# Vision-transformer tower with windowed attention, full attention and a gated feed-forward block

A Trainium2 kernel in raw Bass, and a series of changes to it. Each change is traced through the code, then its result is given.

The kernel runs window attention, a QKV projection, full attention over 3136 tokens with eight heads, and a gated feed-forward block, one stage after another. In `full_attention` the work is 8 phases (an image and four heads) of 7 halves, each half taking 448 queries through 100 scores: PE writes scores to `ps_s`, ACT exponentiates them into `prob`, PE weighs values into `ps_o`, and Pool adds tiles whose totals PE gathers in `ps_d`. Between the scores of one half, PE also fills `ps_m` with one of the seven `slots` of a phase's 714 `entries`, which find row maxima, mostly those of the coming half; DVE reduces them, PE transposes the negated maxima at each "turn", and SP copies them into the last row of `queries`. Counting semaphores order everything: `m_ready` and `m_used` pass `ps_m` banks, `s_ready` and `exp_done` pass `ps_s` banks, and `q_in`, `k_in` and `shift_in` count DMA arrivals in steps of 16. DVE also copies `ps_o` out and takes reciprocals of `den` in eight pieces, which Pool multiplies in.

## The inputs

The reference program's inputs, by name, type and shape:

~~~text
x: float32 [4, 256, 56, 56]
L0_tok_w1: float32 [768, 256]
L0_tok_b1: float32 [768]
L0_tok_w2: float32 [256, 256]
L0_tok_b2: float32 [256]
L0_tok_pos_emb: float32 [7, 7]
L0_attn_qkv_w: float32 [256, 768]
L0_attn_qkv_b: float32 [768]
L0_attn_proj_w: float32 [256, 256]
L0_attn_proj_b: float32 [256]
L0_attn_rpb_table: float32 [127, 8]
L0_ffn_attention_mask: float32 [8, 1, 1, 4096]
L0_ffn_wr: float32 [256, 1]
L0_ffn_br: float32 [1]
L0_ffn_w1: float32 [256, 1024]
L0_ffn_b1: float32 [1024]
L0_ffn_w2: float32 [1024, 256]
L0_ffn_b2: float32 [256]
~~~

## The kernel

This version passes the check below. Parts that the changes do not touch are left out, as marked.

~~~python
from contextlib import ExitStack
import concourse.bass as bass
from concourse import mybir
ALU = mybir.AluOpType
ACT = mybir.ActivationFunctionType
AX = mybir.AxisListType
F32 = mybir.dt.float32
F32R = mybir.dt.float32r
B = 4
C = 256
CT = C // 128
SIDE = 56
N = SIDE * SIDE
NH = 8
DH = C // NH
WS = 4
GROUP = SIDE // 2 * WS
UNIT = 2 * GROUP
UNITS = B * N // UNIT
HALFROW = SIDE // 2
CH = 448
CHUNKS = B * N // CH
PER_IMAGE = N // CH
QT = 112
NQ = CH // QT
G = 2
HG = NH // G
FIRST = 64
KT = 1 + (N - FIRST) // 128
SLOTS = 5
STACK = 3 * DH
HID = 4 * C
HT = HID // 128
KEEP = max(1, N // 2) - 1
REL = 127
NEG = -1.0e30
EPS = 1e-5
def view(dram, offset, dims):
    return bass.AP(dram.tensor, offset, dims)
ONE = 1
def start_counts(nc, sems, more=None):
    with nc.Block() as block:
        @block.vector
        def _(dve):
            for s in sems:
                dve.sem_inc(s, ONE)
            for s, uses in (more or {}).items():
                dve.sem_inc(s, uses)
def setup_tables(nc, d):
    with ExitStack() as ctx:
        sb = lambda n, s, t=F32: ctx.enter_context(nc.sbuf_tensor(n, s, t))
        sem = lambda n: ctx.enter_context(nc.semaphore(n))
# ... lines 53 to 66 left out
        def _(sp):
# ... lines 68 to 82 left out
            for v in (1, 3):
                for off in (half * GROUP, half):
                    for part in (0, 28):
                        sp.dma_start(table(v, off + part * GROUP, [[GROUP, 28], [1, 28]]), d.negs).then_inc(masked, 16)
                        sp.dma_start(table(v, off + part * GROUP + 28, [[GROUP, 28], [1, 28]]),
                                     d.negs).then_inc(masked, 16)
# ... lines 89 to 98 left out
        def _(act):
            act.dma_start(rel[:, :], d.rpb).then_inc(rel_in, 16)
            act.wait_ge(edge_set, 1)
            act.dma_start(view(d.skew, 0, [[128 * 257, NH], [257, 128], [1, 255]]),
                          edge[:, :].unsqueeze(1).broadcast_to([NH, 128, 255])).then_inc(skewed, 16)
            act.wait_ge(skewed, 16)
            act.dma_start(corner[:, :, :], view(d.skew, 127, [[256, 128], [128 * 257, NH], [1, 128]])
                          ).then_inc(corner_in, 16)
            act.wait_ge(hi_set, 1)
            act.wait_ge(lo_set, 1)
            for g in range(G):
                act.dma_start(d.corner[g, :, 0], corner_hi[:, g * HG:(g + 1) * HG, :].bitcast(F32)).then_inc(corner_out, 16)
                act.dma_start(d.corner[g, :, 1], corner_lo[:, g * HG:(g + 1) * HG, :].bitcast(F32)).then_inc(corner_out, 16)
            act.wait_ge(corner_out, 16 * 2 * G)
        @block.vector
        def _(dve):
            nc.vector.memset(neg[:, :, :], NEG).then_inc(neg_set, 1)
            nc.vector.memset(edge[:, :], 0.0).then_inc(edge_zero, 1)
            dve.wait_ge(rel_in, 16)
            dve.wait_ge(edge_zero, 1)
            nc.vector.tensor_scalar(edge[:, 0:REL], rel[:, :], rel[:, REL - 1:REL], None,
                                    ALU.subtract).then_inc(edge_set, 1)
            dve.wait_ge(corner_in, 16)
            nc.vector.tensor_copy(corner_hi[:, :, :], corner[:, :, :]).then_inc(hi_set, 1)
            dve.wait_ge(hi_set, 1)
            nc.vector.tensor_tensor(corner_lo[:, :, :], corner[:, :, :], corner_hi[:, :, :].bitcast(F32),
                                    ALU.subtract).then_inc(lo_set, 1)
def window_attention(nc, d):
    with ExitStack() as ctx:
        sb = lambda n, s, t=F32: ctx.enter_context(nc.sbuf_tensor(n, s, t))
        ps = lambda n, s: ctx.enter_context(nc.psum_tensor(n, s, F32))
        sems = []
        def sem(name):
            sems.append(ctx.enter_context(nc.semaphore(name)))
            return sems[-1]
# ... lines 134 to 165 left out
        JOBS = 2 * CT + 2
        SCALE = 1.0 / float(DH) ** 0.5
        @block.sync
        def _(sp):
# ... lines 170 to 176 left out
            for u in range(2):
                sp.dma_start(xT[u][:, :, :], d.x[u]).then_inc(x_in[u], 16)
            def pair(m, last_row):
                sp.wait_ge(logit_ready, ONE + 4 * m)
                for half in range(2):
# ... lines 182 to 207 left out
        def _(pool):
            nc.gpsimd.memset(ident[:, :], 0.0).then_inc(id_zero, 1)
            pool.wait_ge(id_zero, ONE + 1)
            nc.gpsimd.affine_select(out=ident[:, :], in_=ident[:, :], compare_op=ALU.not_equal, fill=1.0, base=0,
                                    pattern=[[-1, 128]], channel_multiplier=1).then_inc(id_set, 1)
            nc.gpsimd.memset(ones[:, :], 1.0).then_inc(ones_set, 1)
            def shift(k, p):
                pool.wait_ge(top_ready, ONE + k + 1)
                nc.gpsimd.tensor_tensor(logit[p][:, :, :], logit[p][:, :, :],
                                        top[p][:, :].unsqueeze(2).broadcast_to([GROUP, NH, GROUP]),
                                        ALU.subtract).then_inc(shifted, 1)
            with pool.Fori(0, UNITS // 2) as m:
                for k in range(4):
                    shift(4 * m + k, k % 2)
        @block.tensor
        def _(pe):
# ... lines 224 to 237 left out
            def project_v(n, u, half):
# ... lines 239 to 243 left out
                mm.then_inc(qkv_ready, 1)
            def scores(n, u, half):
                k = 2 * n + half
                pe.wait_ge(logit_ready, ONE + k)
# ... lines 248 to 302 left out
        def _(dve):
            dve.wait_ge(consts_in, ONE + 16 * (3 + 2 * CT))
            def logits(n, u, half):
# ... lines 306 to 315 left out
                dve.wait_ge(logit_ready, ONE + k + 1)
                nc.vector.tensor_reduce(top[half][:, :], logit[half][:, :, :], AX.X, ALU.max).then_inc(top_ready, 1)
            def keep_v(n, u):
                for half in range(2):
# ... lines 320 to 393 left out
def project_qkv(nc, d):
    with ExitStack() as ctx:
        sb = lambda n, s, t=F32: ctx.enter_context(nc.sbuf_tensor(n, s, t))
        ps = lambda n, s: ctx.enter_context(nc.psum_tensor(n, s, F32))
        sems = []
        def sem(name):
            sems.append(ctx.enter_context(nc.semaphore(name)))
            return sems[-1]
# ... lines 402 to 437 left out
        QK = 2 * CT
        SCALE = float(DH) ** -0.5
        @block.sync
        def _(sp):
# ... lines 442 to 450 left out
            def stores(m):
                sp.wait_ge(h_kept, ONE + 2 * m + 2)
                sp.dma_start(d.h1[m], h1[:, :, :]).then_inc(h_out, 16)
                for job in range(QK):
                    sp.wait_ge(hi_ready, ONE + QK * m + job + 1)
                    sp.dma_start((d.q, d.k)[job // CT][job % CT, 0][:, bass.ds(m * CH, CH)], hi[job % 2][:, :].bitcast(F32)).then_inc(parts_out[job % 2], 16)
                    sp.wait_ge(lo_ready, ONE + QK * m + job + 1)
                    sp.dma_start((d.q, d.k)[job // CT][job % CT, 1][:, bass.ds(m * CH, CH)], lo[job % 2][:, :].bitcast(F32)).then_inc(parts_out[job % 2], 16)
                sp.wait_ge(v_kept, ONE + 2 * m + 2)
                sp.dma_start(d.v[m].rearrange("(i p) c -> p i c", p=QT), v[:, :, :]).then_inc(v_out, 16)
# ... lines 461 to 475 left out
        def _(pool):
            nc.gpsimd.memset(ident[:, :], 0.0).then_inc(id_zero, 1)
            pool.wait_ge(id_zero, ONE + 1)
            nc.gpsimd.affine_select(out=ident[:, :], in_=ident[:, :], compare_op=ALU.not_equal, fill=1.0, base=0,
                                    pattern=[[-1, 128]], channel_multiplier=1).then_inc(id_set, 1)
            nc.gpsimd.memset(minus_half[:, :], -0.5).then_inc(half_set, 1)
            pool.wait_ge(half_set, ONE + 1)
            def root(m):
                pool.wait_ge(veps_ready, ONE + m + 1)
                nc.gpsimd.tensor_tensor(rstd[:, :], veps[:, :], minus_half[:, :], ALU.pow).then_inc(rstd_ready, 1)
            def low(m, job):
                pool.wait_ge(hi_ready, ONE + QK * m + job + 1)
                pool.wait_ge(parts_out[job % 2], ONE + 32 * (QK // 2 * m + job // 2))
                nc.gpsimd.tensor_tensor(lo[job % 2][:, :], full[job % 2][:, :], hi[job % 2][:, :].bitcast(F32),
                                        ALU.subtract).then_inc(lo_ready, 1)
            root(0)
            with pool.Fori(0, CHUNKS - 1) as m:
                root(m + 1)
                for job in range(QK):
                    low(m, job)
            for job in range(QK):
                low(CHUNKS - 1, job)
# ... lines 498 to 597 left out
        def _(act):
            def keep_xT(m):
                act.wait_ge(v_ready, ONE + 2 * m)
                for c in range(CT):
                    act.wait_ge(xT_ready, ONE + CT * m + c + 1)
                    nc.scalar.activation(xnT[:, c, :], ps_x[:, c, 0:CH], ACT.Copy).then_inc(xT_kept, 1)
            def keep(m):
                for job in range(QK):
                    act.wait_ge(q_ready, ONE + QK * m + job + 1)
                    act.wait_ge(lo_ready, ONE + QK * m + job - job % 2)
                    nc.scalar.activation(full[job % 2][:, :], ps_q[:, job % 2, 0:CH], ACT.Identity,
                                         bias=bias_col[:, job:job + 1],
                                         scale=SCALE if job < CT else 1.0).then_inc(full_ready, 1)
            act.wait_ge(bias_set, ONE + 1)
            keep_xT(0)
            with act.Fori(0, CHUNKS - 1) as m:
                keep(m)
                keep_xT(m + 1)
            keep(CHUNKS - 1)
BLK = 128
AHEAD = 5 * BLK
PHASES = B * G
GROUP_BLOCKS = [range(-(-7 * s // 2), -(-7 * (s + 1) // 2)) for s in range(PER_IMAGE)]
TILE_BLOCK = [7 * s // 2 for s in range(PER_IMAGE)]
MAX_EACH = HG * PER_IMAGE
SPILLS = [10, 22, 10, 22, 10, 22, 16]
TURN_AFTER = 3
SUM_TILES = [(1, 2, 3, 4)] + [(t, t + 1, t + 2) for t in range(5, 23, 3)] + [(23, 24)]
def max_entries():
    entries, ends = [], []
    for s, blocks in enumerate(GROUP_BLOCKS):
        entries += [("max", s, blocks[0], j, c) for j in range(HG) for c in range(PER_IMAGE)]
        for p in range(2):
            entries += [("max", s, r, j, c) for r in blocks[1:] for j in (2 * p, 2 * p + 1) for c in range(PER_IMAGE)]
            entries.append(("turn", s, p))
    for e in [e for e in entries if e[0] == "turn"]:
        at = entries.index(e)
        entries.remove(e)
        entries.insert(min(len(entries), at + TURN_AFTER), e)
    maxes, need = 0, [MAX_EACH * (blocks[-1] + 1) + spill for blocks, spill in zip(GROUP_BLOCKS, SPILLS)]
    need[-1] -= SPILLS[-1]
    for n, e in enumerate(entries):
        maxes += e[0] == "max"
        if maxes == need[len(ends)] and (n + 1 == len(entries) or entries[n + 1][0] == "max"):
            ends.append(n + 1)
    begins = [SPILLS[-1]] + ends[:-1]
    slots = [[(e, 0) for e in range(a, z)] for a, z in zip(begins, ends)]
    slots[-1] += [(e, 1) for e in range(SPILLS[-1])]
    return entries, slots
def full_attention(nc, d):
    with ExitStack() as ctx:
        sb = lambda n, s, t=F32: ctx.enter_context(nc.sbuf_tensor(n, s, t))
        ps = lambda n, s: ctx.enter_context(nc.psum_tensor(n, s, F32))
        sems = []
        def sem(name):
            sems.append(ctx.enter_context(nc.semaphore(name)))
            return sems[-1]
        keys = [sb(f"keys{u}", [STACK + 1, HG, N], F32R) for u in range(2)]
        queries = [sb(f"queries{u}", [STACK + 1, HG, AHEAD], F32R) for u in range(2)]
        values = [sb(f"values{u}", [128, KT, HG * DH]) for u in range(2)]
        corner_hi = sb("corner_hi3", [128, HG, BLK], F32R)
        corner_lo = sb("corner_lo3", [128, HG, BLK], F32R)
        prob = sb("prob3", [128, SLOTS, HG, CH])
        tile_sum = [sb(f"tile_sum{i}", [128, HG, CH]) for i in range(2)]
        ident = sb("ident3", [128, 128])
        ident_r = sb("ident_r", [128, 128], F32R)
        ones = sb("ones3", [128, 2, DH])
        tops = sb("tops", [BLK, HG, 4, PER_IMAGE])
        shift = sb("shift", [BLK, 2, KT, 2])
        shift_rows = [sb(f"shift_rows{p}", [8, BLK], F32R) for p in range(2)]
        den = sb("den3", [128, CH])
        out = [sb(f"out{i}", [128, CH]) for i in range(2)]
        SB = 3
        MB = 3
        ps_s = ps("ps_s3", [128, SB, 512])
        ps_m = ps("ps_m", [128, MB, 512])
        ps_o = ps("ps_o", [128, 512])
        ps_d = ps("ps_d", [128, 512])
        s_ready, exp_done, tile_used, d_used, summed = (
            sem("s_ready3"), sem("exp_done"), sem("tile_used"), sem("d_used"), sem("summed"))
        m_ready, m_used, shift_ready = sem("m_ready"), sem("m_used"), sem("shift_ready")
        id_zero, id_set, idr_set, ones_set, rows_set, tops_set = (
            sem("id_zero3"), sem("id_set3"), sem("idr_set"), sem("ones_set3"), sem("rows_set"), sem("tops_set"))
        k_in = [[sem(f"k_in{u}_{j}") for j in range(HG)] for u in range(2)]
        v_in = [sem(f"v_in{u}") for u in range(2)]
        q_in = [[sem(f"q_in{v}_{pair}") for pair in range(2)] for v in range(2)]
        corner_in, ahead_in = sem("corner_in3"), sem("ahead_in")
        shift_in = [sem(f"shift_in{p}") for p in range(2)]
        o_kept, den_kept, recip_done, out_ready = sem("o_kept3"), sem("den_kept"), sem("recip_done"), sem("out_ready")
        out_out = [sem(f"out_out{u}") for u in range(2)]
        HALVES = PER_IMAGE * PHASES
        TILES = HG * KT
        SUMS = len(SUM_TILES)
        D_ITEMS = SUMS + 1
        BEHIND = SLOTS - 1
        RECIPS = 8
        NORMALIZE_AT = 21
        ROUND = G * PER_IMAGE
        entries, slots = max_entries()
        ENTRIES = len(entries)
        assert ENTRIES % MB == 0
        ADDS = [len(tiles) - 1 for tiles in SUM_TILES]
        ADDS_HALF = sum(ADDS)
        start_counts(nc, sems, {tile_used: BEHIND})
        block = ctx.enter_context(nc.Block())
        class Half:
            def __init__(self, n, k):
                q, r = divmod(k, ROUND)
                self.h = n * ROUND + k
                self.hm = r
                self.s = r % PER_IMAGE
                self.g = r // PER_IMAGE
                self.b = n + q
                self.p = n * G + (G * q + self.g)
                self.u = self.g
                self.v = r % 2
                self.has_before = not (n is FIRST_ROUND and k == 0)
                self.has_next = not (n is FIRST_ROUND and k == HALVES - 1)
        FIRST_ROUND = 0
        def halves(engine, half):
# ... lines 718 to 723 left out
        def after(x):
            n = Half(FIRST_ROUND, x.hm + 1)
            n.h = x.h + 1
            wraps = x.s == PER_IMAGE - 1
            n.p = x.p + int(wraps)
            n.b = x.b + int(wraps and x.g == 1)
            return n
        def last_phase(x):
            return isinstance(x.h, int) and x.h >= HALVES - PER_IMAGE
        def score_bank(hm, i):
            return (i + hm) % SB
        def bank_before(hm, i):
            if i >= SB:
                return i - SB + 1
            before = (hm - 1) % ROUND
            return max(k for k in range(TILES) if score_bank(before, k) == score_bank(hm, i)) + 1 - TILES
        def keys_of(t):
            return (0, FIRST) if t == 0 else (FIRST + 128 * (t - 1), 128)
        def entry_of_turn(s, p):
            return entries.index(("turn", s, p))
        def added(t):
            n = 0
            for tiles, adds in zip(SUM_TILES, ADDS):
                if t in tiles:
                    return n + max(1, tiles.index(t))
                n += adds
        @block.sync
        def _(sp):
            def load_keys(x, j):
                for row, part in ((0, 0), (DH, 1), (2 * DH, 0)):
                    sp.dma_start(keys[x.u][row:row + DH, j, :].bitcast(F32),
                                 d.k[x.g, part, j * DH:(j + 1) * DH, bass.ds(x.b * N, N)]).then_inc(k_in[x.u][j], 16)
            def load_values(x):
                cols = slice(x.g * HG * DH, (x.g + 1) * HG * DH)
                sp.dma_start(values[x.u][0:FIRST, 0, :], d.v_rows[x.b, 0:FIRST, cols]).then_inc(v_in[x.u], 16)
                sp.dma_start(values[x.u][:, 1:KT, :],
                             d.v_rows[x.b, FIRST:N, cols].rearrange("(t p) c -> p t c", p=128)).then_inc(v_in[x.u], 16)
            def load_queries(x):
                at = BLK * TILE_BLOCK[x.s]
                w = min(AHEAD, N - at)
                for pair in range(2):
                    rows = slice(2 * pair * DH, 2 * (pair + 1) * DH)
                    for row, part in ((0, 0), (DH, 0), (2 * DH, 1)):
                        sp.dma_start(queries[x.v][row:row + DH, 2 * pair:2 * pair + 2, 0:w].bitcast(F32),
                                     d.q[x.g, part, rows, bass.ds(x.b * N + at, w)].rearrange("(j d) n -> d j n", j=2)
                                     ).then_inc(q_in[x.v][pair], 16)
            def load_ahead(x):
                for row, part in ((0, 0), (DH, 0), (2 * DH, 1)):
                    sp.dma_start(queries[1 - x.v][row:row + DH, :, 4 * BLK:5 * BLK].bitcast(F32),
                                 d.q[x.g, part, :, bass.ds(x.b * N, BLK)].rearrange("(j d) n -> d j n", j=HG)
                                 ).then_inc(ahead_in, 16)
            def load_corner(x):
                sp.dma_start(corner_hi[:, :, :].bitcast(F32), d.corner[x.g, :, 0]).then_inc(corner_in, 16)
                sp.dma_start(corner_lo[:, :, :].bitcast(F32), d.corner[x.g, :, 1]).then_inc(corner_in, 16)
            def shifts(x, p):
                sp.wait_ge(m_used, ONE + ENTRIES * x.p + entry_of_turn(x.s, p) + 1)
                for j in range(2):
                    sp.dma_start(queries[x.v][STACK:STACK + 1, 2 * p + j, 0:4 * BLK].bitcast(F32),
                                 shift_rows[p][j:8:2, :].bitcast(F32)).then_inc(shift_in[p], 16)
            def store(x):
                sp.wait_ge(out_ready, ONE + x.h + 1)
                sp.dma_start(d.a2[G * PER_IMAGE * x.b + G * x.s + x.g], out[x.v][:, :]).then_inc(out_out[x.v], 16)
            def half(x):
                y = after(x)
                if x.has_next:
                    sp.wait_ge(s_ready, ONE + TILES * x.h)
                    load_queries(y)
                    if y.s == PER_IMAGE - 1 and not last_phase(y):
                        load_ahead(after(y))
                    more = not last_phase(x)
                    if more and x.s < HG:
                        load_keys(phase_after(x), x.s)
                    if more and x.s == 1:
                        load_corner(phase_after(x))
                    if more and x.s == HG:
                        load_values(phase_after(x))
                    shifts(y, 0)
                if x.has_before:
                    store(half_before(x))
                if x.has_next:
                    shifts(y, 1)
# ... lines 805 to 826 left out
        def _(pool):
# ... lines 828 to 838 left out
            def normalize(h, v):
                pool.wait_ge(recip_done, ONE + RECIPS * (h + 1))
                nc.gpsimd.tensor_tensor(out[v][:, :], out[v][:, :], den[:, :], ALU.mult).then_inc(out_ready, 1)
            def half(x):
                n = 0
                for k, tiles in enumerate(SUM_TILES):
                    if x.has_before or k > 1:
                        pool.wait_ge(d_used, ONE + x.h * D_ITEMS + (k if k > 1 else k - 1))
                    for before, t in zip(tiles, tiles[1:]):
                        pool.wait_ge(exp_done, ONE + x.h * TILES + HG * (t + 1))
                        left = prob[:, before % SLOTS, :, :]
                        if before != tiles[0]:
                            pool.wait_ge(summed, ONE + x.h * ADDS_HALF + n)
                            left = tile_sum[k % 2][:, :, :]
                        nc.gpsimd.tensor_tensor(tile_sum[k % 2][:, :, :], left, prob[:, t % SLOTS, :, :],
                                                ALU.add).then_inc(summed, 1)
                        n += 1
                        if t == NORMALIZE_AT and x.has_before:
                            normalize(x.h - 1, 1 - x.v)
# ... lines 858 to 866 left out
        def _(pe):
            pe.wait_ge(idr_set, ONE + 1)
            def score(x, t, j):
                at, k = keys_of(t)
                i = HG * t + j
                if t == 0 and j % 2 == 0:
                    pe.wait_ge(shift_in[j // 2], ONE + 32 * (x.h + 1))
                if x.has_before or i >= SB:
                    pe.wait_ge(exp_done, ONE + x.h * TILES + bank_before(x.hm, i))
                o = ps_s[0:k, score_bank(x.hm, i), :]
                last = t == KT - 1 and x.s == 0
                own = (CH * x.s) % BLK
                mm = nc.tensor.matmul(o[:, 0:CH], keys[x.u][:, j, at:at + k], queries[x.v][:, j, own:own + CH],
                                      start=True, stop=not last, skip_group_check=last)
                if last:
                    for part in (corner_hi, corner_lo):
                        mm = nc.tensor.matmul(o[:, 0:BLK], ident_r[:, :], part[:, j, :],
                                              start=False, stop=part is corner_lo, skip_group_check=True)
                mm.then_inc(s_ready, 1)
            def weigh(x, t):
                pe.wait_ge(exp_done, ONE + x.h * TILES + HG * (t + 1))
                if t == 0:
                    pe.wait_ge(o_kept, ONE + x.h)
                    if x.s == 0:
                        pe.wait_ge(v_in[x.u], ONE + 32 * (x.b + 1))
                for j in range(HG):
                    mm = nc.tensor.matmul(ps_o[j * DH:(j + 1) * DH, 0:CH], values[x.u][:, t, j * DH:(j + 1) * DH],
                                          prob[:, t % SLOTS, j, :], start=(t == 0), stop=(t == KT - 1))
                mm.then_inc(tile_used, 1)
            def total(x, k):
                if k == 0:
                    pe.wait_ge(den_kept, ONE + x.h)
                else:
                    pe.wait_ge(summed, ONE + x.h * ADDS_HALF + sum(ADDS[:k]))
                for j in range(HG):
                    moving = prob[:, 0, j, :] if k == 0 else tile_sum[(k - 1) % 2][:, j, :]
                    mm = nc.tensor.matmul(ps_d[j * DH:(j + 1) * DH, 0:CH], ones[:, int(k > 0), :], moving,
                                          start=(k == 0), stop=(k == SUMS))
                mm.then_inc(d_used, 1)
            def fill(y, e, next_phase):
                kind, group, *what = entries[e]
                p = y.p + next_phase
                if not (isinstance(p, int) and p == 0 and e < MB):
                    pe.wait_ge(m_used, ONE + ENTRIES * p + e - MB + 1)
                if kind == "turn":
                    pair, = what
                    pe.wait_ge(shift_ready, ONE + 2 * PER_IMAGE * p + 2 * group + pair + 1)
                    base = TILE_BLOCK[group]
                    nc.tensor.transpose(ps_m[0:8, e % MB, 0:BLK],
                                        shift[:, pair, base:base + 4, :].rearrange("q b j -> q (b j)"),
                                        ident[:, :]).then_inc(m_ready, 1)
                    return
                r, j, c = what
                u, v = (y.u + next_phase) % 2, (y.v + group + PER_IMAGE * next_phase - y.s) % 2
                very_first = isinstance(p, int) and p == 0 and group == 0
                ahead = r == GROUP_BLOCKS[group][0] and not very_first
                if group == 0 and r == 0 and c == 0:
                    pe.wait_ge(k_in[u][j], ONE + 48 * (y.b + int(next_phase and y.g == 1) + 1))
                    if j == 0 and not very_first:
                        pe.wait_ge(ahead_in, ONE + 48 * p)
                if j % 2 == 0 and c == 0 and r == (0 if very_first else GROUP_BLOCKS[group][1]):
                    pe.wait_ge(q_in[v][j // 2], ONE + 24 * (y.h - y.v) + 48)
                tile = queries[1 - v if ahead else v]
                at = 4 * BLK if ahead else BLK * (r - TILE_BLOCK[group])
                rows = min(BLK, N - BLK * r)
                corner = r == 0 and c == PER_IMAGE - 1
                if corner and j == 0:
                    pe.wait_ge(corner_in, ONE + 32 * (p + 1))
                o = ps_m[0:rows, e % MB, :]
                mm = nc.tensor.matmul(o[:, 0:CH], tile[0:STACK, j, at:at + rows], keys[u][0:STACK, j, c * CH:(c + 1) * CH],
                                      start=True, stop=not corner, skip_group_check=corner)
                if corner:
                    mm = nc.tensor.matmul(o[:, CH - BLK:CH], corner_hi[:, j, :], ident_r[:, :],
                                          start=False, stop=True, skip_group_check=True)
                mm.then_inc(m_ready, 1)
            bursts = {i: [] for i in range(TILES)}
            for t in range(0, KT, 2):
                i = HG * min(t + 2, KT) + 3
                bursts[i % TILES] += [(weigh, k, i >= TILES) for k in range(t, min(t + 2, KT))]
            bursts[HG * 4 + 3].append((total, 0, False))
            for k, tiles in enumerate(SUM_TILES):
                i = HG * tiles[-1] + 15
                while not bursts[i % TILES]:
                    i += 1
                bursts[i % TILES].append((total, k + 1, i >= TILES))
            for i in bursts:
                bursts[i].sort(key=lambda item: not item[2])
            def half(x):
                y = after(x)
                slot = [(e, n) for e, n in slots[y.s] if not (n and last_phase(y))] if x.has_next else []
                done = 0
                for i in range(TILES):
                    score(x, i // HG, i % HG)
                    while done < len(slot) and (done + 1) * TILES <= (i + 1) * len(slot):
                        fill(y, *slot[done])
                        done += 1
                    for what, k, of_before in bursts[i]:
                        if not of_before:
                            what(x, k)
                        elif x.has_before:
                            what(before(x), k)
            def before(x):
                y = Half(FIRST_ROUND, (x.hm - 1) % ROUND)
                y.h = x.h - 1
                return y
            for e in range(slots[0][-1][0] + 1):
                fill(Half(FIRST_ROUND, 0), e, 0)
# ... lines 974 to 977 left out
            weigh(end, KT - 1)
            for i in range(TILES):
                for what, k, of_before in bursts[i]:
                    if of_before and what is total:
                        total(end, k)
        @block.scalar
        def _(act):
            def keep_den(h):
                act.wait_ge(d_used, ONE + D_ITEMS * (h + 1))
                act.wait_ge(out_ready, ONE + h)
                nc.scalar.activation(den[:, :], ps_d[:, 0:CH], ACT.Copy).then_inc(den_kept, 1)
            def half(x):
                for t in range(KT):
                    at, k = keys_of(t)
                    act.wait_ge(tile_used, ONE + x.h * KT + t)
                    if t > SLOTS:
                        act.wait_ge(summed, ONE + x.h * ADDS_HALF + added(t - SLOTS))
                    elif t == SLOTS:
                        act.wait_ge(d_used, ONE + x.h * D_ITEMS + 1)
                    elif x.has_before:
                        act.wait_ge(summed, ONE + (x.h - 1) * ADDS_HALF + added(t + KT - SLOTS))
                    for j in range(HG):
                        i = HG * t + j
                        act.wait_ge(s_ready, ONE + x.h * TILES + i + 1)
                        nc.scalar.activation(prob[0:k, t % SLOTS, j, :], ps_s[0:k, score_bank(x.hm, i), 0:CH],
                                             ACT.Exp).then_inc(exp_done, 1)
                    if t == 3 and x.has_before:
                        keep_den(x.h - 1)
            halves(act, half)
            keep_den(HALVES - 1)
        @block.vector
        def _(dve):
            def take(y, e, next_phase):
                kind, group, *what = entries[e]
                p = y.p + next_phase
                dve.wait_ge(m_ready, ONE + ENTRIES * p + e + 1)
                if kind == "turn":
                    pair, = what
                    dve.wait_ge(shift_in[pair], ONE + 32 * y.h)
                    nc.vector.tensor_copy(shift_rows[pair][:, :], ps_m[0:8, e % MB, 0:BLK]).then_inc(m_used, 1)
                    return
                r, j, c = what
                blocks = GROUP_BLOCKS[group]
                rows = min(BLK, N - BLK * r)
                nc.vector.tensor_reduce(tops[0:rows, j, r - blocks[0], c:c + 1], ps_m[0:rows, e % MB, 0:CH],
                                        AX.X, ALU.max).then_inc(m_used, 1)
                if r == blocks[-1] and j % 2 == 1 and c == PER_IMAGE - 1:
                    pair = slice(j - 1, j + 1)
                    dve.wait_ge(m_used, ONE + ENTRIES * p + e + 1)
                    nc.vector.tensor_reduce(shift[:, j // 2, blocks[0]:blocks[-1] + 1, :].rearrange("q b j -> q j b"),
                                            tops[:, pair, 0:len(blocks), :],
                                            AX.X, ALU.max, negate=True).then_inc(shift_ready, 1)
            def keep_out(h, v):
                dve.wait_ge(tile_used, ONE + BEHIND + KT * (h + 1))
                dve.wait_ge(out_out[v], ONE + 8 * (h - v))
                nc.vector.tensor_copy(out[v][:, :], ps_o[:, 0:CH]).then_inc(o_kept, 1)
            def recip(h, piece):
                w = CH // RECIPS
                if piece == 0:
                    dve.wait_ge(den_kept, ONE + h + 1)
                nc.vector.reciprocal(den[:, piece * w:(piece + 1) * w],
                                     den[:, piece * w:(piece + 1) * w]).then_inc(recip_done, 1)
            KEEP_AT = 4
            RECIP_SCORES = [2 * HG * (k + 3) + HG for k in range(RECIPS)]
            def half(x):
                y = after(x)
                slot = [(e, n) for e, n in slots[y.s] if not (n and last_phase(y))] if x.has_next else []
                pieces = [scores * len(slot) // TILES for scores in RECIP_SCORES]
                for at in range(len(slot) + 1):
                    if at == KEEP_AT * int(x.has_next) and x.has_before:
                        keep_out(x.h - 1, 1 - x.v)
                    for piece in range(RECIPS):
                        if at == pieces[piece] and x.has_before:
                            recip(x.h - 1, piece)
                    if at < len(slot):
                        take(y, *slot[at])
            nc.vector.memset(tops[:, :, :, :], 0.0).then_inc(tops_set, 1)
            nc.vector.memset(shift[:, :, :, :], 0.0).then_inc(tops_set, 1)
            nc.vector.memset(ones[0:FIRST, 0, :], 1.0).then_inc(ones_set, 1)
            nc.vector.memset(ones[FIRST:128, 0, :], 0.0).then_inc(ones_set, 1)
            for u in range(2):
                nc.vector.memset(values[u][FIRST:128, 0, :], 0.0).then_inc(ones_set, 1)
            nc.vector.memset(prob[FIRST:128, 0, :, :], 0.0).then_inc(ones_set, 1)
            dve.wait_ge(tops_set, ONE + 2)
            for e in range(slots[0][-1][0] + 1):
                take(Half(FIRST_ROUND, 0), e, 0)
            halves(dve, half)
            end = HALVES - 1
            keep_out(end, end % 2)
            for piece in range(RECIPS):
                recip(end, piece)
def gated_ffn(nc, d):
    with ExitStack() as outer:
        osb = lambda n, s, t=F32: outer.enter_context(nc.sbuf_tensor(n, s, t))
        xnT = osb("xnT4", [128, CHUNKS, CT, CH])
        gate = osb("gate", [QT, B, PER_IMAGE * NQ])
        project_out(nc, d, xnT, gate)
        ffn(nc, d, xnT, gate)
def project_out(nc, d, xnT, gate):
    with ExitStack() as ctx:
        sb = lambda n, s, t=F32: ctx.enter_context(nc.sbuf_tensor(n, s, t))
        ps = lambda n, s: ctx.enter_context(nc.psum_tensor(n, s, F32))
        sems = []
        def sem(name):
            sems.append(ctx.enter_context(nc.semaphore(name)))
            return sems[-1]
        w = sb("w_proj", [128, CT, C])
        bias = sb("bias_proj", [QT, NQ, C])
# ... lines 1086 to 1209 left out
        def _(act):
            with act.Fori(0, CHUNKS) as m:
                for c in range(CT):
                    act.wait_ge(xT_ready, ONE + CT * (m + 1) + c + 1)
                    nc.scalar.activation(xnT[:, m, c, :], ps_x[:, c, 0:CH], ACT.Copy).then_inc(xT_kept, 1)
# ... lines 1215 to 1255 left out
def ffn(nc, d, xnT, gate):
    with ExitStack() as ctx:
        sb = lambda n, s, t=F32: ctx.enter_context(nc.sbuf_tensor(n, s, t))
        ps = lambda n, s: ctx.enter_context(nc.psum_tensor(n, s, F32))
        sems = []
        def sem(name):
            sems.append(ctx.enter_context(nc.semaphore(name)))
            return sems[-1]
        TILES = N // QT
# ... lines 1265 to 1292 left out
        OPS = 4 * TILES - 2
        BUFFER = [j % 2 for j in range(PER_IMAGE - 1)] + [2]
        USES = [BUFFER.count(i) for i in range(3)]
        @block.sync
        def _(sp):
            sp.dma_start(row[0][:, :], view(d.gate, 0, [[0, QT], [1, N]])).then_inc(row_in[0], 16)
            sp.dma_start(w_up[:, :, :], d.w_up.rearrange("(t p) n -> p t n", p=128)).then_inc(consts_in, 16)
            sp.dma_start(w_down[:, :, :], d.w_down.rearrange("(t p) n -> p t n", p=128)).then_inc(consts_in, 16)
            sp.dma_start(b_up[:, :], d.b_up.rearrange("(t p) -> p t", p=128),
                         allow_slow_non_contiguous=True).then_inc(consts_in, 16)
            sp.dma_start(b_down[:, :], view(d.b_down, 0, [[0, QT], [1, C]])).then_inc(consts_in, 16)
            sp.dma_start(row[1][:, :], view(d.gate, N, [[0, QT], [1, N]])).then_inc(row_in[1], 16)
            def load(m, i):
                sp.dma_start(base[i][:, :, :], d.base[m]).then_inc(base_in[i], 16)
            def store(m):
                sp.wait_ge(out_ready, ONE + NQ * (m + 1))
                sp.dma_start(d.out[m].rearrange("(i p) c -> p i c", p=QT), out[:, :, :]).then_inc(out_out, 16)
            def image(b, last=False):
                for j in range(PER_IMAGE):
                    after = [k for k in range(j + 1, j + 1 + PER_IMAGE) if BUFFER[k % PER_IMAGE] == BUFFER[j]][0]
                    store(PER_IMAGE * b + j)
                    if after < PER_IMAGE or not last:
                        load(PER_IMAGE * b + after, BUFFER[j])
            for j, i in [(0, 0), (1, 1), (PER_IMAGE - 1, 2)]:
                load(j, i)
            for b in range(B):
                if 2 <= b + 1 < B:
                    sp.wait_ge(counted, ONE + OPS * b)
                    sp.dma_start(row[(b + 1) % 2][:, :], view(d.gate, (b + 1) * N, [[0, QT], [1, N]])
                                 ).then_inc(row_in[(b + 1) % 2], 16)
                image(b, b == B - 1)
            sp.wait_ge(out_out, ONE + 16 * CHUNKS)
        @block.gpsimd
        def _(pool):
            nc.gpsimd.memset(earlier[:, :], 1.0).then_inc(tri_one, 1)
            pool.wait_ge(tri_one, ONE + 1)
            nc.gpsimd.affine_select(out=earlier[:, :], in_=earlier[:, :], compare_op=ALU.is_gt, fill=0.0, base=0,
                                    pattern=[[-1, QT]], channel_multiplier=1).then_inc(tri_set, 1)
        @block.tensor
        def _(pe):
            pe.wait_ge(consts_in, ONE + 64)
            def up(m, t):
                if t < 4:
                    pe.wait_ge(h_kept, ONE + HT * m)
                else:
                    pe.wait_ge(h_kept, ONE + HT * m + t - 3)
                for c in range(CT):
                    mm = nc.tensor.matmul(ps_h[:, t % 4, 0:CH], w_up[:, c, t * 128:(t + 1) * 128], xnT[:, m, c, :],
                                          start=(c == 0), stop=(c == CT - 1))
                mm.then_inc(h_ready, 1)
            def down(m, r):
                pe.wait_ge(h_kept, ONE + HT * (m + 1))
                pe.wait_ge(y_kept, ONE + NQ * m)
                for t in range(HT):
                    mm = nc.tensor.matmul(ps_y[0:QT, r, 0:C], hT[:, t, r * QT:(r + 1) * QT], w_down[:, t, :],
                                          start=(t == 0), stop=(t == HT - 1))
                mm.then_inc(y_ready, 1)
            with pe.Fori(0, CHUNKS) as m:
                for t in range(HT):
                    up(m, t)
                for r in range(NQ):
                    down(m, r)
        @block.scalar
        def _(act):
            act.wait_ge(consts_in, ONE + 64)
            with act.Fori(0, CHUNKS) as m:
                act.wait_ge(y_ready, ONE + NQ * m)
                for t in range(HT):
                    act.wait_ge(h_ready, ONE + HT * m + t + 1)
                    nc.scalar.activation(hT[:, t, :], ps_h[:, t % 4, 0:CH], ACT.Gelu_apprx_tanh,
                                         bias=b_up[:, t:t + 1]).then_inc(h_kept, 1)
        @block.vector
        def _(dve):
# ... lines 1366 to 1369 left out
            def compare(b, i):
                a, z = i * QT, (i + 1) * QT
                mine = own[:, i:i + 1]
                gates = row[b % 2]
                def tally(lo, hi, op, slot):
                    nc.vector.tensor_scalar(hits[:, i % 2, lo:hi], gates[:, lo:hi], mine, 0.0, op, ALU.add,
                                            accum_out=count[:, i, slot:slot + 1]).then_inc(counted, 1)
                if i > 1:
                    dve.wait_ge(counted, ONE + OPS * b + 4 * (i - 1) - 1)
# ... lines 1379 to 1429 left out
def vit_tower(nc, d):
    def scratch(name, shape, dt=F32):
        return nc.dram_tensor(name, shape, dt, kind="Internal").ap()
# ... lines 1433 to 1450 left out
def kernel(**inputs):
# ... lines 1452 to 1484 left out
    for name, a in arrays.items():
        a = np.ascontiguousarray(a)
        launch[f"in_{name}"] = a
        ap = nc.dram_tensor(f"in_{name}", a.shape, mb.dt.from_np(a.dtype), kind="ExternalInput").ap()
        d.__dict__[name] = ap
    d.out = nc.dram_tensor("out", (CHUNKS, CH, C), F32, kind="ExternalOutput").ap()
# ... lines 1491 to 1494 left out
~~~

## The check

Each version is built for the chip and then run in the instruction-level simulator with its race detector on. The run must end, and the outputs must be finite and agree with the reference within bounds. A version can fail by a data race (a PSUM bank conflict among them), a semaphore race, a deadlock, NaN or inf, wrong values, a read of memory that it has not written, or a refusal by the build. The simulator fills memory that was never written with NaN and refuses most reads of bytes that still belong to an earlier tile.

## Change 1, to the kernel above

~~~diff
--- before.py
+++ after.py
@@ -620,8 +620,8 @@
 GROUP_BLOCKS = [range(-(-7 * s // 2), -(-7 * (s + 1) // 2)) for s in range(PER_IMAGE)]
 TILE_BLOCK = [7 * s // 2 for s in range(PER_IMAGE)]
 MAX_EACH = HG * PER_IMAGE
-SPILLS = [10, 22, 10, 22, 10, 22, 16]
-TURN_AFTER = 3
+SPILLS = [10, 16, 10, 16, 10, 16, 10]
+TURN_AFTER = 4
 SUM_TILES = [(1, 2, 3, 4)] + [(t, t + 1, t + 2) for t in range(5, 23, 3)] + [(23, 24)]
 def max_entries():
     entries, ends = [], []
@@ -679,8 +679,7 @@
         id_zero, id_set, idr_set, ones_set, rows_set, tops_set = (
             sem("id_zero3"), sem("id_set3"), sem("idr_set"), sem("ones_set3"), sem("rows_set"), sem("tops_set"))
         k_in = [[sem(f"k_in{u}_{j}") for j in range(HG)] for u in range(2)]
-        v_in = [sem(f"v_in{u}") for u in range(2)]
-        q_in = [[sem(f"q_in{v}_{pair}") for pair in range(2)] for v in range(2)]
+        v_in, q_in = [sem(f"v_in{u}") for u in range(2)], [sem(f"q_in{u}") for u in range(2)]
         corner_in, ahead_in = sem("corner_in3"), sem("ahead_in")
         shift_in = [sem(f"shift_in{p}") for p in range(2)]
         o_kept, den_kept, recip_done, out_ready = sem("o_kept3"), sem("den_kept"), sem("recip_done"), sem("out_ready")
@@ -741,6 +740,8 @@
             return (0, FIRST) if t == 0 else (FIRST + 128 * (t - 1), 128)
         def entry_of_turn(s, p):
             return entries.index(("turn", s, p))
+        def max_bank(u, e):
+            return (e + u * ENTRIES) % MB
         def added(t):
             n = 0
             for tiles, adds in zip(SUM_TILES, ADDS):
@@ -766,7 +767,7 @@
                     for row, part in ((0, 0), (DH, 0), (2 * DH, 1)):
                         sp.dma_start(queries[x.v][row:row + DH, 2 * pair:2 * pair + 2, 0:w].bitcast(F32),
                                      d.q[x.g, part, rows, bass.ds(x.b * N + at, w)].rearrange("(j d) n -> d j n", j=2)
-                                     ).then_inc(q_in[x.v][pair], 16)
+                                     ).then_inc(q_in[x.v], 16)
             def load_ahead(x):
                 for row, part in ((0, 0), (DH, 0), (2 * DH, 1)):
                     sp.dma_start(queries[1 - x.v][row:row + DH, :, 4 * BLK:5 * BLK].bitcast(F32),
@@ -924,8 +925,8 @@
                     pe.wait_ge(k_in[u][j], ONE + 48 * (y.b + int(next_phase and y.g == 1) + 1))
                     if j == 0 and not very_first:
                         pe.wait_ge(ahead_in, ONE + 48 * p)
-                if j % 2 == 0 and c == 0 and r == (0 if very_first else GROUP_BLOCKS[group][1]):
-                    pe.wait_ge(q_in[v][j // 2], ONE + 24 * (y.h - y.v) + 48)
+                if j == 0 and c == 0 and r == (0 if very_first else GROUP_BLOCKS[group][1]):
+                    pe.wait_ge(q_in[v], ONE + 24 * (y.h - y.v) + 48)
                 tile = queries[1 - v if ahead else v]
                 at = 4 * BLK if ahead else BLK * (r - TILE_BLOCK[group])
                 rows = min(BLK, N - BLK * r)
@@ -1037,20 +1038,18 @@
                     dve.wait_ge(den_kept, ONE + h + 1)
                 nc.vector.reciprocal(den[:, piece * w:(piece + 1) * w],
                                      den[:, piece * w:(piece + 1) * w]).then_inc(recip_done, 1)
-            KEEP_AT = 4
-            RECIP_SCORES = [2 * HG * (k + 3) + HG for k in range(RECIPS)]
+            FIRST_RECIP, RECIP_STEP, KEEP_AT = 24, 6, 4
             def half(x):
                 y = after(x)
                 slot = [(e, n) for e, n in slots[y.s] if not (n and last_phase(y))] if x.has_next else []
-                pieces = [scores * len(slot) // TILES for scores in RECIP_SCORES]
-                for at in range(len(slot) + 1):
+                for at in range(max(len(slot), FIRST_RECIP + RECIP_STEP * RECIPS)):
                     if at == KEEP_AT * int(x.has_next) and x.has_before:
                         keep_out(x.h - 1, 1 - x.v)
-                    for piece in range(RECIPS):
-                        if at == pieces[piece] and x.has_before:
-                            recip(x.h - 1, piece)
                     if at < len(slot):
                         take(y, *slot[at])
+                    piece, off = divmod(at - FIRST_RECIP, RECIP_STEP)
+                    if off == 0 and 0 <= piece < RECIPS and x.has_before:
+                        recip(x.h - 1, piece)
             nc.vector.memset(tops[:, :, :, :], 0.0).then_inc(tops_set, 1)
             nc.vector.memset(shift[:, :, :, :], 0.0).then_inc(tops_set, 1)
             nc.vector.memset(ones[0:FIRST, 0, :], 1.0).then_inc(ones_set, 1)
~~~

The change alters `SPILLS` and `TURN_AFTER`, replaces the per-pair `q_in` semaphores with one per query buffer, adds `max_bank`, and places the reciprocals at fixed entry counts. Two things are to be checked: whether the `q_in` wait in `fill` is reached only once every `load_queries` transfer into that buffer has landed, and whether each `recip` can get `den_kept` without holding up the entries it depends on.

`load_queries` still runs `for pair in range(2):` over three parts, so one call issues six transfers, each with `.then_inc(q_in[x.v], 16)`: 96 counts per fill of a buffer. In half 0 SP loads half 1 into `queries[1]`, which takes `q_in[1]` from 1 to 97. PE's wait for that half, at `r` 5 and `j` 0, is `ONE + 24 * (y.h - y.v) + 48`, that is 49. The Trainium skill's page "DMA: Bandwidth & Descriptors" states that completion is not FIFO per issuing engine. Any mix of the six can supply the 48, so the matmul may read rows of head 0 still in flight, and heads 2 and 3 have no wait of their own. At half 3 the wait asks for 97, which the first fill alone reaches.

`recip` first waits behind `take` of `slot[24]`. `keep_den` needs the last total, issued after score 11, and follows score 15, by which PE has issued at most 16 * 114 // 100 = 18 entries, all taken. That place holds; the semaphore race on `q_in[1]` stands.

Verdict: it fails with a semaphore race.

Result: the version failed with a semaphore race.

~~~text
SemaphoreRace: PE (I-3834) waits for semaphore $186 q_in1 >= 49, which can be met by SP (I-2128) (incremented it to 17), SP (I-2129) (incremented it to 33), SP (I-2130) (incremented it to 49) and also by SP (I-2131) (incremented it to 65), SP (I-2132) (incremented it to 81), SP (I-2133) (incremented it to 97): on hardware the wait may pass after either.
~~~

## Change 2, to the kernel above

~~~diff
--- before.py
+++ after.py
@@ -620,8 +620,8 @@
 GROUP_BLOCKS = [range(-(-7 * s // 2), -(-7 * (s + 1) // 2)) for s in range(PER_IMAGE)]
 TILE_BLOCK = [7 * s // 2 for s in range(PER_IMAGE)]
 MAX_EACH = HG * PER_IMAGE
-SPILLS = [10, 22, 10, 22, 10, 22, 16]
-TURN_AFTER = 3
+SPILLS = [10, 16, 10, 16, 10, 16, 10]
+TURN_AFTER = 4
 SUM_TILES = [(1, 2, 3, 4)] + [(t, t + 1, t + 2) for t in range(5, 23, 3)] + [(23, 24)]
 def max_entries():
     entries, ends = [], []
@@ -679,8 +679,7 @@
         id_zero, id_set, idr_set, ones_set, rows_set, tops_set = (
             sem("id_zero3"), sem("id_set3"), sem("idr_set"), sem("ones_set3"), sem("rows_set"), sem("tops_set"))
         k_in = [[sem(f"k_in{u}_{j}") for j in range(HG)] for u in range(2)]
-        v_in = [sem(f"v_in{u}") for u in range(2)]
-        q_in = [[sem(f"q_in{v}_{pair}") for pair in range(2)] for v in range(2)]
+        v_in, q_in = [sem(f"v_in{u}") for u in range(2)], [sem(f"q_in{u}") for u in range(2)]
         corner_in, ahead_in = sem("corner_in3"), sem("ahead_in")
         shift_in = [sem(f"shift_in{p}") for p in range(2)]
         o_kept, den_kept, recip_done, out_ready = sem("o_kept3"), sem("den_kept"), sem("recip_done"), sem("out_ready")
@@ -761,12 +760,10 @@
             def load_queries(x):
                 at = BLK * TILE_BLOCK[x.s]
                 w = min(AHEAD, N - at)
-                for pair in range(2):
-                    rows = slice(2 * pair * DH, 2 * (pair + 1) * DH)
-                    for row, part in ((0, 0), (DH, 0), (2 * DH, 1)):
-                        sp.dma_start(queries[x.v][row:row + DH, 2 * pair:2 * pair + 2, 0:w].bitcast(F32),
-                                     d.q[x.g, part, rows, bass.ds(x.b * N + at, w)].rearrange("(j d) n -> d j n", j=2)
-                                     ).then_inc(q_in[x.v][pair], 16)
+                for row, part in ((0, 0), (DH, 0), (2 * DH, 1)):
+                    sp.dma_start(queries[x.v][row:row + DH, :, 0:w].bitcast(F32),
+                                 d.q[x.g, part, :, bass.ds(x.b * N + at, w)].rearrange("(j d) n -> d j n", j=HG)
+                                 ).then_inc(q_in[x.v], 16)
             def load_ahead(x):
                 for row, part in ((0, 0), (DH, 0), (2 * DH, 1)):
                     sp.dma_start(queries[1 - x.v][row:row + DH, :, 4 * BLK:5 * BLK].bitcast(F32),
@@ -924,8 +921,8 @@
                     pe.wait_ge(k_in[u][j], ONE + 48 * (y.b + int(next_phase and y.g == 1) + 1))
                     if j == 0 and not very_first:
                         pe.wait_ge(ahead_in, ONE + 48 * p)
-                if j % 2 == 0 and c == 0 and r == (0 if very_first else GROUP_BLOCKS[group][1]):
-                    pe.wait_ge(q_in[v][j // 2], ONE + 24 * (y.h - y.v) + 48)
+                if j == 0 and c == 0 and r == (0 if very_first else GROUP_BLOCKS[group][1]):
+                    pe.wait_ge(q_in[v], ONE + 24 * (y.h - y.v) + 48)
                 tile = queries[1 - v if ahead else v]
                 at = 4 * BLK if ahead else BLK * (r - TILE_BLOCK[group])
                 rows = min(BLK, N - BLK * r)
~~~

The change alters `SPILLS` and `TURN_AFTER`, and loads all heads of a query part in one transfer counted on one `q_in` semaphore per buffer. Two things are to be checked: whether the single `q_in` wait at `j == 0` covers all transfers that `load_queries` counts for every head, and whether the new `slots` put each turn before the scores that wait on its `shift_in`.

`load_queries` issues three transfers, one per 32-row part, each writing `[row:row + DH, :, 0:w]`, all four heads, and each counting 16: 48 per fill. A buffer is filled every second half, so `y.h - y.v` is twice the number of its earlier fills, and `ONE + 24 * (y.h - y.v) + 48` is the full count of every fill so far; SP's next fill of that buffer stands behind an `s_ready` wait for all scores of half `y`. A group's `blocks[0]` entries are `ahead` and read the other buffer; the first to read the new tile is `blocks[1]`, `j` 0, `c` 0, where the wait stands. PE issues the other heads behind it, so one wait covers them. For the very first group the wait stands at `r` 0.

`max_entries` moves a turn four places back, and the smallest spill is 10, so turn `(s, 1)` stays inside `slots[s]`; `(6, 1)` closes the list. PE runs `slots[y.s]` one half before half `y`, and the opening loop runs entries 0 to 123, with turns at 74 and 117. Every turn thus precedes on PE the score that waits for `ONE + 32 * (x.h + 1)`. The turn's own wait on `shift_ready` needs maxima that PE issued before it, and the `store` between SP's two `shifts` needs a `normalize` that Pool does before that score's half, so there is no circle.

Verdict: it passes the check.

Result: the version passed the check.

## Change 3, to the kernel above

~~~diff
--- before.py
+++ after.py
@@ -620,8 +620,8 @@
 GROUP_BLOCKS = [range(-(-7 * s // 2), -(-7 * (s + 1) // 2)) for s in range(PER_IMAGE)]
 TILE_BLOCK = [7 * s // 2 for s in range(PER_IMAGE)]
 MAX_EACH = HG * PER_IMAGE
-SPILLS = [10, 22, 10, 22, 10, 22, 16]
-TURN_AFTER = 3
+SPILLS = [10, 16, 10, 16, 10, 16, 10]
+TURN_AFTER = 4
 SUM_TILES = [(1, 2, 3, 4)] + [(t, t + 1, t + 2) for t in range(5, 23, 3)] + [(23, 24)]
 def max_entries():
     entries, ends = [], []
@@ -667,8 +667,8 @@
         shift_rows = [sb(f"shift_rows{p}", [8, BLK], F32R) for p in range(2)]
         den = sb("den3", [128, CH])
         out = [sb(f"out{i}", [128, CH]) for i in range(2)]
-        SB = 3
-        MB = 3
+        SB = 2
+        MB = 4
         ps_s = ps("ps_s3", [128, SB, 512])
         ps_m = ps("ps_m", [128, MB, 512])
         ps_o = ps("ps_o", [128, 512])
@@ -695,7 +695,7 @@
         ROUND = G * PER_IMAGE
         entries, slots = max_entries()
         ENTRIES = len(entries)
-        assert ENTRIES % MB == 0
+        assert 2 * ENTRIES % MB == 0
         ADDS = [len(tiles) - 1 for tiles in SUM_TILES]
         ADDS_HALF = sum(ADDS)
         start_counts(nc, sems, {tile_used: BEHIND})
@@ -741,6 +741,8 @@
             return (0, FIRST) if t == 0 else (FIRST + 128 * (t - 1), 128)
         def entry_of_turn(s, p):
             return entries.index(("turn", s, p))
+        def max_bank(u, e):
+            return (e + u * ENTRIES) % MB
         def added(t):
             n = 0
             for tiles, adds in zip(SUM_TILES, ADDS):
@@ -905,19 +907,19 @@
                 mm.then_inc(d_used, 1)
             def fill(y, e, next_phase):
                 kind, group, *what = entries[e]
-                p = y.p + next_phase
+                p, u = y.p + next_phase, (y.u + next_phase) % 2
                 if not (isinstance(p, int) and p == 0 and e < MB):
                     pe.wait_ge(m_used, ONE + ENTRIES * p + e - MB + 1)
                 if kind == "turn":
                     pair, = what
                     pe.wait_ge(shift_ready, ONE + 2 * PER_IMAGE * p + 2 * group + pair + 1)
                     base = TILE_BLOCK[group]
-                    nc.tensor.transpose(ps_m[0:8, e % MB, 0:BLK],
+                    nc.tensor.transpose(ps_m[0:8, max_bank(u, e), 0:BLK],
                                         shift[:, pair, base:base + 4, :].rearrange("q b j -> q (b j)"),
                                         ident[:, :]).then_inc(m_ready, 1)
                     return
                 r, j, c = what
-                u, v = (y.u + next_phase) % 2, (y.v + group + PER_IMAGE * next_phase - y.s) % 2
+                v = (y.v + group + PER_IMAGE * next_phase - y.s) % 2
                 very_first = isinstance(p, int) and p == 0 and group == 0
                 ahead = r == GROUP_BLOCKS[group][0] and not very_first
                 if group == 0 and r == 0 and c == 0:
@@ -932,7 +934,7 @@
                 corner = r == 0 and c == PER_IMAGE - 1
                 if corner and j == 0:
                     pe.wait_ge(corner_in, ONE + 32 * (p + 1))
-                o = ps_m[0:rows, e % MB, :]
+                o = ps_m[0:rows, max_bank(u, e), :]
                 mm = nc.tensor.matmul(o[:, 0:CH], tile[0:STACK, j, at:at + rows], keys[u][0:STACK, j, c * CH:(c + 1) * CH],
                                       start=True, stop=not corner, skip_group_check=corner)
                 if corner:
@@ -1009,17 +1011,17 @@
         def _(dve):
             def take(y, e, next_phase):
                 kind, group, *what = entries[e]
-                p = y.p + next_phase
+                p, u = y.p + next_phase, (y.u + next_phase) % 2
                 dve.wait_ge(m_ready, ONE + ENTRIES * p + e + 1)
                 if kind == "turn":
                     pair, = what
                     dve.wait_ge(shift_in[pair], ONE + 32 * y.h)
-                    nc.vector.tensor_copy(shift_rows[pair][:, :], ps_m[0:8, e % MB, 0:BLK]).then_inc(m_used, 1)
+                    nc.vector.tensor_copy(shift_rows[pair][:, :], ps_m[0:8, max_bank(u, e), 0:BLK]).then_inc(m_used, 1)
                     return
                 r, j, c = what
                 blocks = GROUP_BLOCKS[group]
                 rows = min(BLK, N - BLK * r)
-                nc.vector.tensor_reduce(tops[0:rows, j, r - blocks[0], c:c + 1], ps_m[0:rows, e % MB, 0:CH],
+                nc.vector.tensor_reduce(tops[0:rows, j, r - blocks[0], c:c + 1], ps_m[0:rows, max_bank(u, e), 0:CH],
                                         AX.X, ALU.max).then_inc(m_used, 1)
                 if r == blocks[-1] and j % 2 == 1 and c == PER_IMAGE - 1:
                     pair = slice(j - 1, j + 1)
~~~

The change alters `SPILLS` and `TURN_AFTER`, moves one PSUM bank from `ps_s` to `ps_m`, and picks the `ps_m` bank by `max_bank`. Two things are to be checked: whether `max_bank` gives entries `MB` apart the same bank across phases, as the `m_used` wait assumes, and whether `bank_before` names the last score in the same `ps_s` bank across halves when `SB` is 2.

`ENTRIES` is 700 maxima plus 14 turns, 714, which leaves 2 modulo 4, while 1428 leaves 0. Phase `p` has the parity of its `u`, so `max_bank(u, e)` equals (714p + e) modulo 4, a running count across phases. `fill` waits on `m_used` for `ENTRIES * p + e - MB + 1`, all entries through the one four earlier, which used the same bank. Entry 0 of an odd phase takes bank 2; entry 710 before it also had bank 2. `take` addresses by the same function and increments `m_used` on the reading instruction itself, so PE never meets DVE in a `ps_m` bank.

With `SB` 2, score `i` from 2 on waits for `i - 1` exps of its half, through score `i - 2`, its predecessor in the bank. `ROUND` is 14, so `hm` changes parity at every half, the wrap included. Score 0 shares its bank with score 99 of the half before and waits for all its exps; score 1 shares with 98, and `bank_before` gives -1. The banks total 2 + 4 + 1 + 1 = 8, and turns moved by 4 stay within spills of at least 10.

Verdict: it passes the check.

Result: the version passed the check.

## Change 4, on top of change 2

~~~diff
--- before.py
+++ after.py
@@ -902,7 +902,7 @@
                 mm.then_inc(d_used, 1)
             def fill(y, e, next_phase):
                 kind, group, *what = entries[e]
-                p = y.p + next_phase
+                p, u = y.p + next_phase, (y.u + next_phase) % 2
                 if not (isinstance(p, int) and p == 0 and e < MB):
                     pe.wait_ge(m_used, ONE + ENTRIES * p + e - MB + 1)
                 if kind == "turn":
@@ -1034,20 +1034,18 @@
                     dve.wait_ge(den_kept, ONE + h + 1)
                 nc.vector.reciprocal(den[:, piece * w:(piece + 1) * w],
                                      den[:, piece * w:(piece + 1) * w]).then_inc(recip_done, 1)
-            KEEP_AT = 4
-            RECIP_SCORES = [2 * HG * (k + 3) + HG for k in range(RECIPS)]
+            FIRST_RECIP, RECIP_STEP, KEEP_AT = 24, 6, 4
             def half(x):
                 y = after(x)
                 slot = [(e, n) for e, n in slots[y.s] if not (n and last_phase(y))] if x.has_next else []
-                pieces = [scores * len(slot) // TILES for scores in RECIP_SCORES]
-                for at in range(len(slot) + 1):
+                for at in range(max(len(slot), FIRST_RECIP + RECIP_STEP * RECIPS)):
                     if at == KEEP_AT * int(x.has_next) and x.has_before:
                         keep_out(x.h - 1, 1 - x.v)
-                    for piece in range(RECIPS):
-                        if at == pieces[piece] and x.has_before:
-                            recip(x.h - 1, piece)
                     if at < len(slot):
                         take(y, *slot[at])
+                    piece, off = divmod(at - FIRST_RECIP, RECIP_STEP)
+                    if off == 0 and 0 <= piece < RECIPS and x.has_before:
+                        recip(x.h - 1, piece)
             nc.vector.memset(tops[:, :, :, :], 0.0).then_inc(tops_set, 1)
             nc.vector.memset(shift[:, :, :, :], 0.0).then_inc(tops_set, 1)
             nc.vector.memset(ones[0:FIRST, 0, :], 1.0).then_inc(ones_set, 1)
~~~

The change places the reciprocals at fixed entry counts instead of fractions of the slot, and assigns `u` beside `p` at the top of `fill`. Two things are to be checked: whether all `RECIPS` pieces run in every half with a predecessor, including one with an empty slot, and whether the `den_kept` wait in `recip` can be met while later `take` calls are held back.

The loop runs `max(len(slot), FIRST_RECIP + RECIP_STEP * RECIPS)` times, at least 24 + 48 = 72. The pieces fall at 24, 30 and so on to 66, all below 72. Slots hold 92 to 114 entries, 98 for the last group of the last phase. Half 55 has an empty slot: it still makes 72 trips, with `keep_out` at 0 because `KEEP_AT * int(x.has_next)` is 0. Every half with a predecessor therefore issues all eight pieces, and the closing lines serve half 55 itself.

At piece 0 DVE has already taken `slot[0]` to `slot[24]` and copied `ps_o` at 4. ACT reaches `keep_den` after score 15, and the last total it counts is issued after score 11. Through score 15 PE issues at most 16 * 114 // 100 = 18 entries, whose `m_used` waits are met by takes already made. `out_ready` comes from `normalize` in the half before. So `den_kept` arrives without a further `take`. The extra `u` in `fill` is overwritten by the same expression before its first use.

Verdict: it passes the check.

Result: the version passed the check.
